# A change to a kernel

A Trainium2 kernel in raw Bass. Each change is traced through the code before it is run; then its result is given, and at the end why.

## The inputs

From the reference program:

~~~python
kernel_name = 'mk_adaln_d2_jaxref_r8_f4f94f'
~~~

The reference program's inputs, by name, type and shape:

~~~text
L0_attn_hidden_states: float32 [8, 512, 128]
L0_attn_Wq: float32 [128, 1024]
L0_attn_Wk: float32 [128, 256]
L0_attn_Wv: float32 [128, 256]
L0_attn_Wo: float32 [1024, 128]
L0_ffn_gate_w: float32 [8, 128]
L0_ffn_w1: float32 [8, 128, 512]
L0_ffn_w2: float32 [8, 512, 128]
L0_c: float32 [8, 128]
L0_wmod: float32 [128, 768]
L1_attn_w_q: float32 [128, 128]
L1_attn_w_k: float32 [128, 128]
L1_attn_w_v: float32 [128, 128]
L1_attn_w_o: float32 [128, 128]
L1_attn_rel_emb: float32 [65, 8]
L1_ffn_W1: float32 [8, 128, 512]
L1_ffn_b1: float32 [8, 512]
L1_ffn_W2: float32 [8, 512, 128]
L1_ffn_b2: float32 [8, 128]
L1_ffn_Wr: float32 [128, 8]
L1_ffn_br: float32 [8]
L1_c: float32 [8, 128]
L1_wmod: float32 [128, 768]
~~~

## The kernel

This version passes the check below. Parts that the changes do not touch are left out, as marked.

~~~python
from contextlib import ExitStack
import concourse.bass as bass
import numpy as np
from concourse import mybir
F32 = mybir.dt.float32
BF16 = mybir.dt.bfloat16
U32 = mybir.dt.uint32
ALU = mybir.AluOpType
ACT = mybir.ActivationFunctionType
AX = mybir.AxisListType
P = 128
B, S, D = 8, 512, 128
NT = S // P
BANK = 512
H0, KV0, HD0 = 16, 4, 64
PAIRS = H0 // 2
# ... lines 17 to 20 left out
GRP = 4
# ... lines 22 to 24 left out
HALF = 4
EPS = 1e-5
NEG = -1e30
# ... lines 28 to 34 stand in the diff
PARTS_K, PARTS_Q = (0, 0, 1, 1, 0, 2), (0, 1, 0, 1, 2, 0)
ROWS = HD1 * len(PARTS_K)
PARTS_OF_GROUP = ((1, 0, 4), (3, 0, 2), (3, 2, 2), (0, 0, 4), (2, 0, 2), (2, 2, 2))
NP = len(PARTS_OF_GROUP)
NG = H1 // GRP
# ... lines 40 to 42 left out
QUAD = 32
TABLES1 = QUAD + 2 * S + 4 * D + BAND_W + (NCH + 2) * P + P + 1 + HD1
SLOTS = 256
TILES = 2 * B * S // SLOTS + E - 1
TILES_OF = B * S // SLOTS
# ... lines 48 to 52 left out
class Waits:
    def __init__(self, engine):
        self.engine, self.seen = engine, {}
    def wait_ge(self, sem, value):
        if value > self.seen.get(sem.name, 0):
            self.engine.wait_ge(sem, value)
            self.seen[sem.name] = value
# ... lines 60 to 62 left out
    def mark(self, ins):
        self.n += 1
        ins.then_inc(self.sem, 1)
    def wait(self):
        self.waits.wait_ge(self.sem, self.n)
class Step:
    def __init__(self, kind, **of):
        self.kind = kind
        self.of = of
        self.aux = self.pool = self.n = None
    def __getitem__(self, name):
        return self.of[name]
class Order:
    def __init__(self, aux=0, pool=0):
        self.steps, self.aux, self.pool, self.count = [], aux, pool, {}
    def add(self, kind, aux=0, pool=0, **of):
        s = Step(kind, **of)
        s.aux, s.n = self.aux, self.count.get(kind, 0)
        self.aux += aux
        self.pool += pool
        s.pool = self.pool
        self.count[kind] = s.n + 1
        self.steps.append(s)
        return s
# ... lines 87 to 96 left out
def shape_constants():
# ... lines 98 to 100 left out
    out = {
        "rope0": np.stack([np.tile(c0, (P // HD0, 1)), np.tile(s0, (P // HD0, 1))], 1),
        "rope1": np.stack([np.tile(c1, (P // HD1, 1)), np.tile(s1, (P // HD1, 1))], 1),
# ... lines 104 to 106 left out
        "iota": np.tile(np.arange(P, dtype=np.float32), (P, 1)),
# ... lines 108 to 114 left out
    out["table2"] = np.concatenate([
        np.tile(np.arange(E) * B * S + 1, (P, NT)),
        (np.arange(2)[:, None] * B * S + n[None, :] * P).reshape(1, -1) + p[:, None],
        np.tile(np.arange(TILES_OF) * SLOTS, (P, 1)),
        np.tile(np.arange(TILES), (P, 1))], 1).astype(np.float32)
# ... lines 120 to 130 left out
def build(nc, t, out):
    ctx = ExitStack()
    with ctx:
        def sb(name, shape, dt=F32):
            return ctx.enter_context(nc.sbuf_tensor(name, shape, dt))
        def semaphore(name):
            return ctx.enter_context(nc.semaphore(name))
        psum = ctx.enter_context(nc.psum_tensor("psum", [P, 8, BANK], F32))
        xT = sb("xT", [P, B * S])
        ffw = sb("ffw", [P, 2 * E * F])
        w1 = ffw[:, 0:E * F].rearrange("p (e f) -> p e f", e=E)
        w2 = ffw[:, E * F:2 * E * F].rearrange("p (e c d) -> p e c d", e=E, c=FC)
        arena = sb("arena", [P, ARENA])
        ident = sb("ident", [P, P])
# ... lines 145 to 150 stand in the diff
        mod = sb("mod", [P, 2, 6, B])
        modg = sb("modg", [P, 2, 2, 2, B])
        prob = sb("prob", [P, 2, 4 * BANK])
        causal_f = prob[:, 0, 0:P]
        colmax = sb("colmax", [P, 2, BANK])
        rowmax = sb("rowmax", [P, 2, GRP], BF16)
        hT = sb("hT", [P, 2, S])
        rope_a = sb("rope_a", [P, 2, S])
        rope_b = sb("rope_b", [P, 2, S])
        raw = sb("raw", [P, 2, S])
        ctx_sum = sb("ctx_sum", [P, 2, 2, BANK])
# ... lines 162 to 173 left out
        def carve(shape, restart=False):
            if restart:
                Arena.at = 0
            n = int(np.prod(shape))
            a = arena[:, Arena.at:Arena.at + n]
            Arena.at += n
            assert Arena.at <= ARENA, Arena.at
            names = "abcd"[:len(shape)]
            if len(shape) == 1:
                return a
            return a.rearrange(f"p ({' '.join(names)}) -> p {' '.join(names)}",
                               **{k: v for k, v in zip(names, shape)})
# ... lines 186 to 204 stand in the diff
        Arena.at = attention_at
        onehot = carve([NT * E * CAP]).bitcast(BF16).rearrange("p (z n e c) -> p z n e c", z=2, n=NT, e=E)
# ... lines 207 to 299 left out
        def tokens_of(L, which, b):
            tok = xn1 if L else xn[:, b * NT:(b + 1) * NT, :]
            z = b % 2 if L else which == "f"
            return (tok, SC_A, SH_A, z) if which == "a" else (tok, SC_B, SH_B, z)
        def q_repeated(b, h):
# ... lines 305 to 317 stand in the diff
            return a.rearrange("p (h q) -> p h q", q=P)[:, :, c * CH:(c + 1) * CH]
        def probs_of(i):
            r, at = PROB_AT[i]
            return prob1[r][:, at // BANK:at // BANK + i + 1, :]
# ... lines 322 to 325 left out
        def band_round(r, i):
            chunks = [(q, 2 * q + r, 0) for q in range(3)]
            if r < 2:
                chunks.append((3, 6 + r, 0))
            elif i:
                chunks.append((3, r - 2, 1))
            return chunks
# ... lines 333 to 339 stand in the diff
        cm_at, cm_counts = {}, {"v": 0, "a": 0}
        units = []
# ... lines 342 to 344 left out
        cm1_at, cm1_counts = {}, {"v": 0, "a": 0}
        def finish_rotations():
# ... lines 347 to 353 stand in the diff
            if L:
                z = 0
            else:
                turned["n"] += 1
                z = turned["n"] % 2
                if any(p["z"] == z for p in turned["pending"]):
                    finish_rotations()
            s = add("project", aux=1, pool=1 if not L and b == 0 else 2, L=L, what=what, b=b, i=i, z=z,
                    prev=turned["last"][z])
            projected[L, what, b, i] = s
            turned["pending"].append(s)
        def tokens(L, which, b):
            tokened[L, which, b] = add("tokens", aux=1, L=L, which=which, b=b)
        def stat(L, which, b):
            st_of[L, which, b] = add("stat", pool=2, L=L, which=which, b=b)
        def center(L, which, b):
            centered[L, which, b] = add("center", L=L, which=which, b=b)
        def norm(L, which, b):
            normed_h[L, which, b] = add("norm", aux=1, L=L, which=which, b=b)
        def value0(b, half):
            value_of[b, half] = add("value0", aux=1, b=b, half=half)
        def out_proj(b, i):
            out_of[b, i] = add("out_proj", aux=1, b=b, i=i)
        def router0(b):
# ... lines 378 to 393 stand in the diff
            def transposed():
                sel_at[half] = add("sel_transposed", aux=1, half=half)
# ... lines 396 to 402 stand in the diff
                    units.append({"b": b, "q": q, "m": q // 2, "i": i, "k0": k0, "n": len(units)})
            def scores(u):
                add("scores", u=u)
# ... lines 406 to 441 stand in the diff
            for k, f in enumerate(steps):
                side.setdefault(first + k * (last - first + 1) // len(steps), []).append(f)
# ... lines 444 to 474 stand in the diff
            if n == 1:
                before_gather(0)
        for b in range(HALF):
# ... lines 478 to 484 stand in the diff
        slots_transposed = choose.pop()
# ... lines 486 to 539 left out
        def prepare1_steps(b):
            first = prepare1(b)
# ... lines 542 to 555 left out
        def attention1(side):
# ... lines 557 to 566 left out
            def maxima(n):
                if n < UNITS1:
                    add("maxima1", u=units1[n])
# ... lines 570 to 613 left out
        side = {-1: [lambda: qload(0), lambda: qload(1), lambda: value1(0), lambda: qmask(0), lambda: qload(2),
# ... lines 615 to 634 left out
        attention1(side)
        barrier()
# ... lines 637 to 643 stand in the diff
        d_const, d_x0, d_x, d_w0, d_wo, d_ff0, d_w1, d_iota, d_router, d_fill, d_table2 = (
            semaphore(n) for n in ("d_const", "d_x0", "d_x", "d_w0", "d_wo", "d_ff0", "d_w1", "d_iota",
                                   "d_router", "d_fill", "d_table2"))
        d_parts = {w: semaphore(f"d_parts_{w}") for w in ("key", "query")}
        d_qf = semaphore("d_qf")
        d_qraw = [semaphore(f"d_qraw{z}") for z in range(2)]
        d_stack = [{w: semaphore(f"d_stack_{w}{z}") for w in ("key", "query")} for z in range(2)]
# ... lines 651 to 663 left out
        aux_full, aux_drained, pool_done, dve_chain = (
            semaphore(n) for n in ("aux_full", "aux_drained", "pool_done", "dve_chain"))
        x_full, x_loaded, moments_ready, normed, rot_a, swapped, key_rest = (
            semaphore(n) for n in ("x_full", "x_loaded", "moments_ready", "normed", "rot_a", "swapped", "key_rest"))
        scored, colmax_dve, colmax_act, max0_full, max0_done, shifted, prob_ready, ctx_full, ctx_drained, recip = (
            semaphore(n) for n in ("scored", "colmax_dve", "colmax_act", "max0_full", "max0_done", "shifted",
                                   "prob_ready", "ctx_full", "ctx_drained", "recip"))
# ... lines 671 to 695 left out
        with nc.Block() as block:
            @block.sync
            def _(sp):
# ... lines 699 to 716 left out
                for s in order.steps:
# ... lines 718 to 736 left out
                    elif s.kind == "rotated" and s["L"]:
                        b, what = s["b"], s["what"]
# ... lines 739 to 795 left out
            def _(pe):
                w = Waits(pe)
                def mm(o, lhsT, rhs, start, stop=True):
                    return pe.matmul(o, lhsT, rhs, start=start, stop=stop, skip_group_check=True)
# ... lines 800 to 806 left out
                for s in order.steps:
# ... lines 808 to 827 left out
                    elif k == "norm":
                        tok, _, _, _ = tokens_of(s["L"], s["which"], s["b"])
# ... lines 830 to 833 left out
                        ins.then_inc(aux_full, 1)
                    elif k == "project":
# ... lines 836 to 842 left out
                        mm(psum[:, AUX, :], weight, hT[:, b % 2 if L else 0, :], True).then_inc(aux_full, 1)
                    elif k == "value0":
# ... lines 845 to 848 left out
                        ins.then_inc(aux_full, 1)
                    elif k == "scores":
# ... lines 851 to 853 left out
                        w.wait_ge(prob_ready, n - 1)
                        w.wait_ge(x_loaded, B)
                        w.wait_ge(pool_done, max(rotated[0, "query", b, 2 * q].pool, rotated[0, "query", b, 2 * q + 1].pool,
# ... lines 857 to 877 stand in the diff
                                               ident[:, :])
                        ins.then_inc(max0_full, 1)
                    elif k == "shift":
# ... lines 881 to 893 stand in the diff
                        b, m, i, n = (u[x] for x in ("b", "m", "i", "n"))
# ... lines 895 to 905 stand in the diff
                        b, g, i, h0, nh, n = (u[x] for x in ("b", "g", "i", "h0", "nh", "n"))
                        W = nh * P
                        r0 = 64 * (b % 2)
                        w.wait_ge(prob1_ready, n - 1)
                        w.wait_ge(d_stack[b % 2]["key"], stack_value(b))
                        w.wait_ge(d_stack[b % 2]["query"], stack_value(b))
# ... lines 912 to 920 left out
                        for r in range(4):
                            for q, c, before in band_round(r, i):
                                keys = slice(QUAD * q, QUAD * (q + 1))
# ... lines 924 to 937 left out
                    elif k == "shift1":
                        u = s["u"]
                        i, nh, n = u["i"], u["nh"], u["n"]
                        W = nh * P
                        w.wait_ge(max_done, n + 1)
                        for j in range(0, i + 1, BANK // W):
                            nj = min(BANK // W, i + 1 - j)
# ... lines 945 to 950 left out
                    elif k == "bv":
# ... lines 952 to 955 left out
                        for c in range(4 * half, 4 * half + 4):
                            cols = psum[:, BV, (c % 4) * P:(c % 4 + 1) * P]
# ... lines 958 to 983 left out
                    elif k == "out_proj":
                        b, i = s["b"], s["i"]
                        w.wait_ge(pool_done, late_of[b, 2 * KP - 1, i].pool)
# ... lines 987 to 993 stand in the diff
                        for n in range(NT):
                            ins = mm(psum[:, AUX, n * E:(n + 1) * E], hT[:, 1, n * P:(n + 1) * P], gate, start=(n == 0))
                        ins.then_inc(aux_full, 1)
                    elif k == "sel_load":
                        half = s["half"]
                        rows = HALF * E
# ... lines 1000 to 1005 left out
                        ins.then_inc(aux_full, 1)
                    elif k == "sel_transposed":
                        rows = HALF * E
# ... lines 1009 to 1014 left out
                        ins.then_inc(aux_full, 1)
# ... lines 1016 to 1067 left out
                    elif k == "slots":
                        r = s["r"]
                        rows = HALF * E
# ... lines 1071 to 1175 left out
            def _(act):
# ... lines 1177 to 1179 left out
                for s in order.steps:
# ... lines 1181 to 1183 left out
                    elif k == "xload":
                        b = s["b"]
                        w.wait_ge(x_full, b + 1)
                        act.copy(xT[:, b * S:(b + 1) * S], psum[:, b % 4, :]).then_inc(x_loaded, 1)
                    elif k == "tokens":
                        tok, _, _, _ = tokens_of(s["L"], s["which"], s["b"])
                        w.wait_ge(aux_full, s.aux + 1)
                        if s["L"] and s["which"] == "f":
                            act.copy(x_tokens[:, s["b"], :, :], psum[:, AUX, :].rearrange("p (n d) -> p n d", n=NT))
                        act.copy(tok, psum[:, AUX, :].rearrange("p (n d) -> p n d", n=NT)).then_inc(aux_drained, 1)
                    elif k == "norm":
                        L, b = s["L"], s["b"]
                        _, sc_row, sh_row, z = tokens_of(L, s["which"], b)
                        w.wait_ge(mod_ready, 1)
                        w.wait_ge(aux_full, s.aux + 1)
                        act.activation(hT[:, z, :], psum[:, AUX, :], ACT.Identity, scale=mod[:, L, sc_row, b:b + 1],
                                       bias=mod[:, L, sh_row, b:b + 1]).then_inc(aux_drained, 1)
                    elif k == "project":
                        z = s["z"]
                        if s["prev"]:
                            w.wait_ge(pool_done, s["prev"].pool)
                        w.wait_ge(aux_full, s.aux + 1)
                        act.copy(raw[:, z, :], psum[:, AUX, :]).then_inc(aux_drained, 1)
# ... lines 1207 to 1232 stand in the diff
                        w.wait_ge(scored1, n + 1)
                        act.copy(colmax[:, n % 2, :], slot(n)[:, 0:BANK]).then_inc(colmax1_act, 1)
                    elif k == "exp1":
                        u = s["u"]
                        G, i, h0, nh, n = (u[x] for x in ("G", "i", "h0", "nh", "n"))
                        W = nh * P
                        w.wait_ge(bv_full, 4 * G if PROB_AT[i][0] == 0 else 4 * G - 2)
                        w.wait_ge(shifted1, n + 1)
                        act.activation(probs_of(i)[:, :, h0 * P:(h0 + nh) * P],
                                       slot(n)[:, 0:(i + 1) * W].rearrange("p (j c) -> p j c", c=W), ACT.Exp,
                                       scale=HD1 ** -0.5).then_inc(prob1_ready, 1)
                    elif k == "qmask":
                        a, quarter = s["a"], s["quarter"]
                        w.wait_ge(d_w1, W1)
                        w.wait_ge(d_qraw[a % 2], 16 * GRP * (a // 2 + 1))
# ... lines 1248 to 1254 left out
                    elif k == "drain1":
                        G = s["G"]
                        w.wait_ge(folded, fold_of[G, 0, 1].n + 1)
                        if G:
                            w.wait_ge(aux_full, turn_of[G - 1].aux + 1)
                        act.copy(ctx_grp, psum[:, CTX, :]).then_inc(ctx1_drained, 1)
                    elif k == "values":
                        u = s["u"]
                        n = u["n"]
# ... lines 1264 to 1274 stand in the diff
                    elif k == "router0":
                        b = s["b"]
                        w.wait_ge(router_done, b)
                        w.wait_ge(aux_full, s.aux + 1)
                        act.copy(gexp[:, :, :], psum[:, AUX, 0:NT * E].rearrange("p (n e) -> p n e", n=NT)).then_inc(
                            aux_drained, 1)
                        w.wait_ge(r_shift, b + 1)
                        act.activation(gexp[:, :, :], gexp[:, :, :], ACT.Exp).then_inc(r_exp, 1)
                    elif k == "split_prob":
# ... lines 1284 to 1286 left out
                        act.copy(prob_parts[:, :, bs, :, 0], prob_tok[:, :, bs, :]).then_inc(split_cast, 1)
                        w.wait_ge(pool_done, s.pool - 1)
                        act.copy(prob_parts[:, :, bs, :, 1], prob_rest[:, :, bs, :]).then_inc(split_cast, 1)
                    elif k == "before_gather":
                        b = s["b"]
                        z = b % 2
                        tok = xn[:, b * NT:(b + 1) * NT, :].rearrange("p n d -> p (n d)")
                        w.wait_ge(aux_drained, drained(normed_h[0, "f", b]))
                        w.wait_ge(gathered, 2 * (b - 1))
                        act.copy(parts[z][:, 0, :], tok).then_inc(parts_cast, 1)
                        w.wait_ge(pool_done, s.pool - 1)
                        act.copy(parts[z][:, 1, :], tok).then_inc(parts_cast, 1)
# ... lines 1299 to 1314 left out
                    elif k == "gains":
                        w.wait_ge(aux_full, s.aux + 1)
                        act.copy(gain[:, 4 * s["half"]:4 * s["half"] + 4, :],
                                 psum[:, AUX, :].rearrange("p (b d) -> p b d", b=4)).then_inc(aux_drained, 1)
                    elif k == "hrow":
                        b = s["b"]
                        w.wait_ge(d_sent[b % 2], 16 * 2 * NT * (b // 2))
                        w.wait_ge(aux_full, s.aux + 1)
# ... lines 1323 to 1339 left out
            @block.vector
            def _(dve):
# ... lines 1342 to 1347 stand in the diff
                w.wait_ge(mod_exp, 1)
                chain.mark(dve.tensor_scalar(mod_e[:, :, :], mod_e[:, :, :], 1.0, None, ALU.add))
                chain.wait()
                chain.mark(dve.reciprocal(mod_e[:, :, :], mod_e[:, :, :]))
# ... lines 1352 to 1373 left out
                for s in order.steps:
# ... lines 1375 to 1377 left out
                    elif k == "stat":
                        L, which, b = s["L"], s["which"], s["b"]
                        tok, _, _, _ = tokens_of(L, which, b)
# ... lines 1381 to 1391 left out
                    elif k == "center":
                        L, which, b = s["L"], s["which"], s["b"]
                        tok, _, _, _ = tokens_of(L, which, b)
# ... lines 1395 to 1399 left out
                    elif k == "project" and not s["L"] and s["b"] == 0:
# ... lines 1401 to 1403 left out
                        if s["prev"]:
                            w.wait_ge(pool_done, s["prev"].pool)
                        dve.tensor_tensor(rope_a[:, z, :], raw[:, z, :], rope0[:, 0, :], ALU.mult).then_inc(rot_a, 1)
                    elif k == "rotated":
                        z = s["z"]
                        w.wait_ge(pool_done, s["of"].pool)
                        if s["L"] == 0 and s["b"] == 0:
                            w.wait_ge(rot_a, s["of"].n + 1)
                        dve.stream_shuffle(raw[:, z, :], rope_b[:, z, :], SWAP).then_inc(swapped, 1)
                        if s["L"] and s["what"] == "key":
                            w.wait_ge(swapped, s.n + 1)
                            w.wait_ge(pool_done, s["prev"].pool)
                            dve.scalar_tensor_tensor(rest, rope_a[:, z, :], rel0_col[:, 0:1], raw[:, z, :],
                                                     ALU.add, ALU.add).then_inc(key_rest, 1)
                    elif k == "scores":
                        u = s["u"]
                        i, n = u["i"], u["n"]
# ... lines 1421 to 1428 stand in the diff
                        w.wait_ge(max0_full, n + 1)
                        w.wait_ge(shifted, n - 1)
                        dve.tensor_reduce(rowmax[:, n % 2, :], psum[:, CTX, :].rearrange("p (h k) -> p h k", h=GRP),
                                          AX.X, ALU.max).then_inc(max0_done, 1)
# ... lines 1433 to 1439 stand in the diff
                        w.wait_ge(aux_full, s.aux + 1)
                        dve.scalar_tensor_tensor(xT[:, cols], psum[:, AUX, 0:P], mod[:, 0, GA_A, b:b + 1], xT[:, cols],
                                                 ALU.mult, ALU.add).then_inc(aux_drained, 1)
                    elif k == "router0":
# ... lines 1444 to 1457 left out
                    elif k.startswith("sel_"):
                        half = s["half"]
                        rows = HALF * E
                        area = scratch[half]
                        pw, work, sel, eq, cum = (area[0:rows, i * S:(i + 1) * S] for i in range(5))
# ... lines 1463 to 1566 left out
                    elif k == "scores1" and s["u"]["i"]:
                        u = s["u"]
                        i, n = u["i"], u["n"]
                        W = u["nh"] * P
# ... lines 1571 to 1723 left out
                for t2 in range(TILES):
# ... lines 1725 to 1729 left out
                    dve.tensor_tensor(y_sum[:, t2 % 2, :, :],
                                      psum[:, 6 + t2 % 2, 0:SLOTS].rearrange("p (s d) -> p s d", d=D),
                                      pack[:, t2 % PACKS, 2 * F + FC:PACK].unsqueeze(1).to_broadcast(
                                          [P, SLOTS // P, D]), ALU.add).then_inc(y2_drained, 1)
# ... lines 1734 to 1751 left out
            def _(pool):
                w = Waits(pool)
                chain = Chain(w, pool_done)
# ... lines 1755 to 1769 stand in the diff
                        chain.mark(pool.tensor_scalar(moments[:, :, 1], moments[:, :, 1], EPS, None, ALU.add))
                        chain.wait()
                        chain.mark(pool.tensor_tensor(rstd[:, :], moments[:, :, 1], minus_half[:, :], ALU.pow))
                    elif k == "project":
# ... lines 1774 to 1782 left out
                    elif k == "rotated":
                        L, what, b, i, z = (s[x] for x in ("L", "what", "b", "i", "z"))
                        w.wait_ge(swapped, s.n + 1)
                        if L == 0:
                            if b == 0:
# ... lines 1788 to 1796 stand in the diff
                                w.wait_ge(key_rest, b + 1)
                                whole = rest
                            else:
                                whole = qf
# ... lines 1801 to 1803 left out
                            w.wait_ge(d_parts[what], 16 * b)
# ... lines 1805 to 1812 left out
                    elif k == "late":
# ... lines 1814 to 1825 stand in the diff
                        bs = slice(half * HALF, (half + 1) * HALF)
# ... lines 1827 to 1834 left out
                    elif k == "before_gather":
                        b = s["b"]
                        z = b % 2
                        tok = xn[:, b * NT:(b + 1) * NT, :].rearrange("p n d -> p (n d)")
# ... lines 1839 to 1858 left out
                for t2 in range(TILES):
                    z = t2 % SENT
                    w.wait_ge(y2_ready, t2 + 1)
                    for h in range(SLOTS // P):
                        pool.indirect_dma_start(
                            y_dram, bass.IndirectOffsetOnAxis(ap=got[:, z, h, D:D + 1].bitcast(U32), axis=0),
                            y_out[:, z, h, :], None, bounds_check=2 * B * S - 1, oob_is_err=False).then_inc(
                                d_y[z], 16)
def kernel(**inputs):
# ... lines 1868 to 1878 stand in the diff
        "band": a["L1_attn_rel_emb"][band_index()].transpose(0, 2, 1).reshape(P, BAND_W),
        "pack": np.concatenate([
            a["L1_ffn_W1"], a["L1_ffn_W2"].reshape(E, FC, P, D).transpose(0, 2, 1, 3).reshape(E, P, F),
            a["L1_ffn_b1"].reshape(E, FC, P).transpose(0, 2, 1),
            np.broadcast_to(a["L1_ffn_b2"][:, None, :], (E, P, D))], 2)[[*range(E), E - 1]],
# ... lines 1884 to 1896 left out
~~~

## The check

Each version is built for the chip and then run in the instruction-level simulator with its race detector on. The run must end, and the outputs must be finite and agree with the reference within bounds. A version can fail by a data race, a semaphore race, a deadlock, NaN or inf, wrong values, a read of memory that it has not written, or a refusal by the build. The simulator fills memory that was never written with NaN and refuses most reads of bytes that still belong to an earlier tile.

## Change 1, to the kernel above

~~~diff
--- before.py
+++ after.py
@@ -28,7 +28,8 @@
 BAND_E0 = P + CH
 BAND_W = BAND_E0 + P
 KP = KV0 // 2
-AQ = 2 * P
+VW = KV0 * HD0
+CW = 3 * P
 NU = H0 // GRP * NT
 MAX, BV, AUX, CTX = 4, 5, 6, 7
 BACKS = 4
@@ -145,6 +146,7 @@
         ident_bf = sb("ident_bf", [P, P], BF16)
         neg_ident = sb("neg_ident", [P, P], BF16)
         ones_bf = sb("ones_bf", [P, P], BF16)
+        ones_col = sb("ones_col", [P, QUAD])
         causal = sb("causal", [P, P], BF16)
         modc = sb("modc", [P, 2, B])
         mod_e = sb("mod_e", [P, 2, B])
@@ -186,19 +188,21 @@
         xn = carve([B * NT, D], restart=True)
         wo = carve([PAIRS, D])
         gate = carve([E])
-        ctxT = carve([PAIRS, S])
+        ctxT = [None, carve([PAIRS, S])]
         attention_at = Arena.at
         wq = carve([D * H0 * HD0 // P])
         wk = carve([KP * P])
         wv = carve([KV0 * HD0])
         rope0 = carve([2, S])
         kq = ffw[:, :]
+        ctxT[0] = carve([PAIRS, S])
         qT = [carve([PAIRS, S]), kq[:, 0:PAIRS * S].rearrange("p (a s) -> p a s", a=PAIRS)]
-        kT = [carve([KP, S]), kq[:, PAIRS * S:(PAIRS + KP) * S].rearrange("p (m s) -> p m s", m=KP)]
-        v_ones = [carve([NT, KV0, P]) for _ in range(2)]
+        kq = kq[:, PAIRS * S:].rearrange("p (c r) -> p c r", c=4)
+        k_pad = [[carve([KP, S]), kq[:, par, 0:KP * S].rearrange("p (m s) -> p m s", m=KP)] for par in range(2)]
+        v0 = [kq[:, 2 + z, :].rearrange("p (n d) -> p n d", n=NT) for z in range(2)]
         select_at = Arena.at
         assert select_at + 5 * S + 9 <= ARENA
-        wmod = ctxT.rearrange("p a s -> p (a s)")[:, 0:12 * D].rearrange("p (a s) -> p a s", a=2)
+        wmod = ctxT[1].rearrange("p a s -> p (a s)")[:, 0:12 * D].rearrange("p (a s) -> p a s", a=2)
         carve([B * NT, D], restart=True)
         hid0 = carve([2, FC, 4 * CAP])
         assert Arena.at <= attention_at
@@ -305,13 +309,9 @@
             a = q_dram[b, HD1 * h:HD1 * (h + 1), :]
             return bass.AP(a.tensor, a.offset, [[0, CH], [S, HD1], [1, S]])
         def scores_of(u):
-            i, k0 = u["i"], u["k0"]
-            banks = 1 + i // 2
-            a = psum[:, k0:k0 + 2 * banks, :].rearrange("p (z k) c -> p z (k c)", z=2)[:, :, 0:(i + 1) * AQ]
-            return a.rearrange("p z (j c) -> p z j c", c=AQ)
+            return psum[:, u["k0"]:u["k0"] + u["i"] + 1, :]
         def prob_of(u):
-            a = prob[:, u["n"] % 2, 0:2 * (u["i"] + 1) * AQ]
-            return a.rearrange("p (z j c) -> p z j c", z=2, c=AQ)
+            return prob[:, u["n"] % 2, 0:(u["i"] + 1) * BANK].rearrange("p (j c) -> p j c", c=BANK)
         def slot(n):
             return psum[:, 2 * (n % 2):2 * (n % 2) + 2, :].rearrange("p k c -> p (k c)")
         def chunk(a, c):
@@ -333,7 +333,7 @@
         def band_slice(c):
             e0 = BAND_E0 - CH * c if c < NCH else BAND_E0 - P - CH * (c - NCH)
             return band[:, e0:e0 + P]
-        order = Order(pool=2)
+        order = Order(pool=3)
         add = order.add
         st_of, centered, normed_h, tokened = {}, {}, {}, {}
         projected, rotated, value_of, out_of, routed, late_of, late_at = {}, {}, {}, {}, {}, {}, {}
@@ -347,7 +347,7 @@
             while turned["pending"]:
                 p = turned["pending"].pop(0)
                 L, what, b, i, z = (p[k] for k in ("L", "what", "b", "i", "z"))
-                n_pool = (4 if what == "key" else 5) if L else 1
+                n_pool = (4 if what == "key" else 5) if L else (2 if what == "key" else 1)
                 s = add("rotated", pool=n_pool, L=L, what=what, b=b, i=i, z=z, of=p, prev=turned["last"][z])
                 rotated[L, what, b, i] = turned["last"][z] = s
         def project(L, what, b, i):
@@ -378,16 +378,14 @@
             routed[b] = add("router0", aux=1, b=b)
         def prepare0(b):
             first = [lambda: stat(0, "a", b), lambda: center(0, "a", b), lambda: norm(0, "a", b)]
-            keys = [lambda i=i: project(0, "key", b, i) for i in range(KP)]
-            queries = [lambda i=i: project(0, "query", b, i) for i in range(PAIRS)]
-            return (first + [keys[0], *queries[0:4], lambda: value0(b, 0), lambda: value0(b, 1)],
-                    [keys[1], *queries[4:]])
+            for i in range(KP):
+                first.append(lambda i=i: project(0, "key", b, i))
+            for i in range(PAIRS):
+                first.append(lambda i=i: project(0, "query", b, i))
+            return first + [lambda: value0(b, 0), lambda: value0(b, 1)]
         def finish0(b):
-            def tok_stat():
-                tokens(0, "f", b)
-                stat(0, "f", b)
             return ([lambda i=i: out_proj(b, i) for i in (3, 1, 2, 0)] +
-                    [tok_stat, lambda: center(0, "f", b), lambda: norm(0, "f", b), lambda: router0(b)])
+                    [lambda: tokens(0, "f", b), lambda: stat(0, "f", b), lambda: center(0, "f", b), lambda: norm(0, "f", b), lambda: router0(b)])
         def select(half):
             def load():
                 add("sel_load", aux=1, half=half)
@@ -396,7 +394,7 @@
             return ([load] + [lambda r=r: add("sel_eight", half=half, r=r) for r in range(CAP // 8)] +
                     [lambda k=k: add(k, half=half) for k in ("sel_threshold", "sel_choice", "sel_slots")] +
                     [transposed])
-        def attention(order_of_units, side, end):
+        def attention(order_of_units, first, side, late_side, end):
             st = units
             for b in range(B):
                 for q, i, k0 in order_of_units:
@@ -406,36 +404,31 @@
                 by = "v" if u["i"] else "a"
                 cm_counts[by] += 1
                 cm_at[u["n"]] = (by, cm_counts[by])
-            def maxima(u):
-                add("maxima", u=u)
-            def values(u):
-                add("values", u=u)
             def late(u):
                 late_of[u["b"], u["q"], u["i"]] = late_at[u["n"]] = add("late", pool=1, u=u)
-            for f in side.get(-1, []):
+            for f in first:
                 f()
                 finish_rotations()
             scores(st[0])
-            maxima(st[0])
+            add("maxima", u=st[0])
             scores(st[1])
             for n, u in enumerate(st):
                 add("shift", u=u)
                 add("exp", u=u)
-                if n:
-                    values(st[n - 1])
-                work = side.get(n, [])
-                for f in work[0:len(work) // 2]:
+                for f in side.get(n, []):
                     f()
                 if n + 1 < len(st):
-                    maxima(st[n + 1])
+                    add("maxima", u=st[n + 1])
                 if n + 2 < len(st):
                     scores(st[n + 2])
+                if n:
+                    add("values", u=st[n - 1])
                 finish_rotations()
-                for f in work[len(work) // 2:]:
-                    f()
                 if n:
                     late(st[n - 1])
-            values(st[-1])
+                for f in late_side.get(n, []):
+                    f()
+            add("values", u=st[-1])
             end()
             late(st[-1])
         def spread_steps(side, steps, first, last):
@@ -444,31 +437,39 @@
         def barrier():
             add("barrier")
         add("xload", b=0)
-        first, rest0 = prepare0(0)
+        prepare_steps = [prepare0(b) for b in range(B)]
+        STAT, CENTER, NORM, K0, K1, Q0, V0 = 0, 1, 2, 3, 4, 5, 5 + PAIRS
         def all_x():
             for b in range(1, B):
                 add("xload", b=b)
-        side = {-1: first + [all_x, lambda: add("constant_parts", pool=1)]}
+        side, late_side = {}, {}
         for b in range(B):
+            n = b * NU
+            for k, step in ((1, K1), (2, Q0 + 4), (3, Q0 + 5), (5, Q0 + 6), (6, Q0 + 7)):
+                side.setdefault(n + k, []).append(prepare_steps[b][step])
+            if b + 1 < B:
+                for k, step in ((7, NORM), (9, V0 + 1), (10, K0), (11, Q0), (13, Q0 + 2), (14, Q0 + 3)):
+                    side.setdefault(n + k, []).append(prepare_steps[b + 1][step])
+                for k, step in ((4, STAT), (5, CENTER), (8, V0), (11, Q0 + 1)):
+                    late_side.setdefault(n + k, []).append(prepare_steps[b + 1][step])
             if b:
-                for k, f in enumerate(finish0(b - 1)):
-                    side.setdefault(b * NU + k, []).append(f)
-            for k, f in enumerate(rest0):
-                side.setdefault(b * NU + k, []).append(f)
-            if b + 1 < B:
-                first, rest0 = prepare0(b + 1)
-                for k, f in zip((1, 2, *range(6, 15)), first):
-                    side.setdefault(b * NU + k, []).append(f)
+                out0, out1, out2, out3, tok, stat_f, center_f, norm_f, router = finish0(b - 1)
+                for k, f in ((0, out0), (4, out1), (8, out2), (12, out3), (15, norm_f)):
+                    side.setdefault(n + k, []).append(f)
+                for k, f in ((12, tok), (13, stat_f), (14, center_f), (15, router)):
+                    late_side.setdefault(n + k, []).append(f)
             if b == HALF + 1:
-                spread_steps(side, select(0), b * NU, (b + 2) * NU - 1)
+                spread_steps(late_side, select(0), n, n + 2 * NU - 1)
+        first = prepare_steps[0]
+        first = [*first[STAT:K1], *first[Q0:Q0 + 4], *first[V0:], all_x, lambda: add("constant_parts", pool=2)]
         order0 = [(q, i, k0) for q in range(2 * KP) for i, k0 in ((3, 0), (1, 4), (2, 0), (0, 4))]
-        attention(order0, side, barrier)
+        attention(order0, first, side, late_side, barrier)
         def split_prob(half):
             split_at[half] = add("split_prob", pool=2, half=half)
         def before_gather(b):
             parts_at[b] = add("before_gather", pool=2, b=b)
         last_steps = finish0(B - 1)
-        for n, f in enumerate(last_steps[0:5]):
+        for n, f in enumerate(last_steps[0:6]):
             f()
             if n == 0:
                 split_prob(0)
@@ -478,7 +479,7 @@
             if b + 1 < HALF:
                 before_gather(b + 1)
             add("gather", b=b)
-            for f in last_steps[5 + b:6 + b]:
+            for f in last_steps[6 + b:7 + b]:
                 f()
         choose = select(1)
         choose.pop(0)()
@@ -637,7 +638,6 @@
         for _, f in route2(B - 1):
             f()
         UNITS = B * NU
-        constants_of = [s for s in order.steps if s.kind == "constant_parts"]
         v_constants = [s for s in order.steps if s.kind == "v_constants"][0]
         POOL_KINDS = ("constant_parts", "stat", "project", "rotated", "late", "split_prob", "before_gather",
                       "v_constants")
@@ -857,21 +857,18 @@
                                                  rotated[0, "key", b, m].pool))
                         for j in range(i + 1):
                             for par in range(2):
-                                rows = slice(HD0 * par, HD0 * (par + 1))
-                                mm(scores_of(u)[:, par, j, :].rearrange("p (a q) -> p a q", a=2),
-                                   kT[z][rows, m, j * P:(j + 1) * P], qT[z][rows, 2 * q:2 * q + 2, i * P:(i + 1) * P],
-                                   start=(j % 2 == 0))
+                                mm(scores_of(u)[:, j, 256 * par:256 * (par + 1)].rearrange("p (a q) -> p a q", a=2),
+                                   k_pad[par][z][:, m, j * P:(j + 1) * P],
+                                   qT[z][:, 2 * q:2 * q + 2, i * P:(i + 1) * P], start=(par == 0))
                         w.wait_ge(consts_ready, 1)
-                        for par in range(2):
-                            ins = mm(scores_of(u)[:, par, i, :], ident_bf[:, :],
-                                     causal[:, :].unsqueeze(1).to_broadcast([P, 2, P]), False)
-                        ins.then_inc(scored, 1)
+                        mm(scores_of(u)[:, i, :], ident_bf[:, :],
+                           causal[:, :].unsqueeze(1).to_broadcast([P, GRP, P]), False).then_inc(scored, 1)
                     elif k == "maxima":
                         u = s["u"]
                         n = u["n"]
                         by, value = cm_at[n]
                         w.wait_ge(colmax_ready[by], value)
-                        w.wait_ge(ctx_drained, n - 1)
+                        w.wait_ge(ctx_drained, n - 2)
                         w.wait_ge(max0_done, n)
                         for h in range(GRP):
                             ins = pe.transpose(psum[:, CTX, h * P:(h + 1) * P], colmax[:, n % 2, h * P:(h + 1) * P],
@@ -881,13 +878,10 @@
                         u = s["u"]
                         i, n = u["i"], u["n"]
                         w.wait_ge(max0_done, n + 1)
-                        for h in range(GRP):
-                            par, a = divmod(h, 2)
-                            for j in range(0, i + 1, 2):
-                                nj = min(2, i + 1 - j)
-                                ins = mm(scores_of(u)[:, par, j:j + nj, a * P:(a + 1) * P],
-                                         rowmax[:, n % 2, h:h + 1].to_broadcast([P, P]),
-                                         neg_ident[:, :].unsqueeze(1).to_broadcast([P, nj, P]), False)
+                        for j in range(i + 1):
+                            for h in range(GRP):
+                                ins = mm(scores_of(u)[:, j, h * P:(h + 1) * P],
+                                         rowmax[:, n % 2, h:h + 1].to_broadcast([P, P]), neg_ident[:, :], False)
                         ins.then_inc(shifted, 1)
                     elif k == "values":
                         u = s["u"]
@@ -895,11 +889,14 @@
                         w.wait_ge(prob_ready, n + 1)
                         w.wait_ge(aux_drained, drained(value_of[b, 1]))
                         w.wait_ge(ctx_drained, n)
-                        w.wait_ge(max0_done, min(n + 2, UNITS))
-                        for par in range(2):
-                            for j in range(i + 1):
-                                ins = mm(psum[:, CTX, par * AQ:(par + 1) * AQ], v_ones[b % 2][:, j, 2 * m + par, :],
-                                         prob_of(u)[:, par, j, :], start=(par + j == 0))
+                        w.wait_ge(max0_done, min(n + 3, UNITS))
+                        for j in range(i + 1):
+                            for c in range(3):
+                                for h in range(GRP):
+                                    d0 = HD0 * (2 * m + h // 2) + QUAD * c
+                                    ins = mm(psum[QUAD * h:QUAD * (h + 1), CTX, c * P:(c + 1) * P],
+                                             v0[b % 2][:, j, d0:d0 + QUAD] if c < 2 else ones_col[:, :],
+                                             prob_of(u)[:, j, h * P:(h + 1) * P], start=(j + c == 0))
                         ins.then_inc(ctx_full, 1)
                     elif k == "scores1":
                         u = s["u"]
@@ -987,7 +984,7 @@
                         w.wait_ge(d_wo, WO)
                         w.wait_ge(aux_drained, s.aux)
                         for p in range(PAIRS):
-                            ins = mm(psum[:, AUX, 0:P], wo[:, p, :], ctxT[:, p, i * P:(i + 1) * P], start=(p == 0))
+                            ins = mm(psum[:, AUX, 0:P], wo[:, p, :], ctxT[b % 2][:, p, i * P:(i + 1) * P], start=(p == 0))
                         ins.then_inc(aux_full, 1)
                     elif k == "router0":
                         w.wait_ge(aux_drained, max(s.aux, drained(normed_h[0, "f", s["b"]])))
@@ -1207,26 +1204,22 @@
                     elif k == "value0":
                         b, half = s["b"], s["half"]
                         w.wait_ge(aux_full, s.aux + 1)
-                        w.wait_ge(pool_done, 2 if b % 2 == 0 else constants_of[0].pool)
                         if b >= 2:
                             w.wait_ge(ctx_full, (b - 1) * NU)
-                        act.copy(v_ones[b % 2][:, 2 * half:2 * half + 2, :, 0:HD0],
-                                 psum[:, AUX, :].rearrange("p (n k d) -> p n k d", n=2, k=KV0)).then_inc(aux_drained, 1)
+                        act.copy(v0[b % 2][:, 2 * half:2 * half + 2, :],
+                                 psum[:, AUX, :].rearrange("p (n d) -> p n d", n=2)).then_inc(aux_drained, 1)
                     elif k == "scores" and s["u"]["i"] == 0:
                         u = s["u"]
                         n = u["n"]
                         w.wait_ge(max0_full, n - 1)
                         w.wait_ge(scored, n + 1)
-                        act.copy(colmax[:, n % 2, :].rearrange("p (z c) -> p z c", z=2),
-                                 scores_of(u)[:, :, 0, :]).then_inc(colmax_act, 1)
+                        act.copy(colmax[:, n % 2, :], scores_of(u)[:, 0, :]).then_inc(colmax_act, 1)
                     elif k == "exp":
                         u = s["u"]
                         n = u["n"]
                         w.wait_ge(ctx_full, n - 1)
                         w.wait_ge(shifted, n + 1)
-                        act.activation(prob_of(u).rearrange("p z j c -> p z (j c)"),
-                                       scores_of(u).rearrange("p z j c -> p z (j c)"), ACT.Exp,
-                                       scale=HD0 ** -0.5).then_inc(prob_ready, 1)
+                        act.activation(prob_of(u), scores_of(u), ACT.Exp, scale=HD0 ** -0.5).then_inc(prob_ready, 1)
                     elif k == "scores1" and s["u"]["i"] == 0:
                         n = s["u"]["n"]
                         w.wait_ge(max_full, n - 1)
@@ -1264,11 +1257,7 @@
                         w.wait_ge(ctx_full, n + 1)
                         if n >= 2:
                             w.wait_ge(pool_done, late_at[n - 2].pool)
-                        for par in range(2):
-                            rows, cols = slice(HD0 * par, HD0 * (par + 1)), slice(AQ * par, AQ * (par + 1))
-                            act.copy(ctx_sum[rows, 0, n % 2, 0:AQ], psum[0:HD0, CTX, cols])
-                            ins = act.copy(ctx_sum[rows, 1, n % 2, 0:AQ], psum[HD0:P, CTX, cols])
-                        ins.then_inc(ctx_drained, 1)
+                        act.copy(ctx_sum[:, 0, n % 2, 0:CW], psum[:, CTX, 0:CW]).then_inc(ctx_drained, 1)
                     elif k == "back1":
                         w.wait_ge(aux_full, s.aux + 1)
                         act.copy(ctx1T, psum[:, AUX, :]).then_inc(aux_drained, 1)
@@ -1342,6 +1331,7 @@
                 w = Waits(dve)
                 chain = Chain(w, dve_chain)
                 dve.memset(ones_bf[:, :], 1.0)
+                dve.memset(ones_col[:, :], 1.0)
                 w.wait_ge(d_const, CONST)
                 dve.tensor_copy(ident_bf[:, :], ident[:, :])
                 dve.tensor_scalar(neg_ident[:, :], ident[:, :], -1.0, None, ALU.mult)
@@ -1421,8 +1411,7 @@
                         if i:
                             w.wait_ge(max0_full, n - 1)
                             w.wait_ge(scored, n + 1)
-                            dve.tensor_reduce(colmax[:, n % 2, :].rearrange("p (z c) -> p z c", z=2),
-                                              scores_of(u).rearrange("p z j c -> p z c j"),
+                            dve.tensor_reduce(colmax[:, n % 2, :], scores_of(u).rearrange("p j c -> p c j"),
                                               AX.X, ALU.max).then_inc(colmax_dve, 1)
                     elif k == "maxima":
                         n = s["u"]["n"]
@@ -1433,7 +1422,7 @@
                     elif k == "late":
                         n = s["u"]["n"]
                         w.wait_ge(ctx_drained, n + 1)
-                        dve.reciprocal(ctx_sum[:, 1, n % 2, 0:AQ], ctx_sum[:, 1, n % 2, 0:AQ]).then_inc(recip, 1)
+                        dve.reciprocal(ctx_sum[:, 0, n % 2, 2 * P:CW], ctx_sum[:, 0, n % 2, 2 * P:CW]).then_inc(recip, 1)
                     elif k == "out_proj":
                         b, i = s["b"], s["i"]
                         cols = slice(b * S + i * P, b * S + (i + 1) * P)
@@ -1755,15 +1744,17 @@
                 def after_last(ins):
                     chain.mark(ins)
                 chain.mark(pool.memset(minus_half[:, :], -0.5))
-                chain.wait()
-                chain.mark(pool.memset(v_ones[0][:, :, :, HD0:P], 1.0))
+                for par in range(2):
+                    chain.wait()
+                    chain.mark(pool.memset(k_pad[par][0][HD0 * (1 - par):HD0 * (2 - par), :, :], 0.0))
                 for s in order.steps:
                     k = s.kind
                     if k == "barrier":
                         meet_all(pool, s)
                     elif k == "constant_parts":
-                        chain.wait()
-                        chain.mark(pool.memset(v_ones[1][:, :, :, HD0:P], 1.0))
+                        for par in range(2):
+                            chain.wait()
+                            chain.mark(pool.memset(k_pad[par][1][HD0 * (1 - par):HD0 * (2 - par), :, :], 0.0))
                     elif k == "stat":
                         chain.wait()
                         w.wait_ge(moments_ready, s.n + 1)
@@ -1788,9 +1779,15 @@
                                 w.wait_ge(rot_a, s["of"].n + 1)
                             if b >= 2:
                                 w.wait_ge(scored, (b - 1) * NU)
-                            whole = (kT if what == "key" else qT)[b % 2][:, i, :]
-                            chain.wait()
-                            chain.mark(pool.tensor_tensor(whole, rope_a[:, z, :], raw[:, z, :], ALU.add))
+                            if what == "key":
+                                for par in range(2):
+                                    rows = slice(HD0 * par, HD0 * (par + 1))
+                                    chain.wait()
+                                    chain.mark(pool.tensor_tensor(k_pad[par][b % 2][rows, i, :], rope_a[rows, z, :],
+                                                                  raw[rows, z, :], ALU.add))
+                            else:
+                                chain.wait()
+                                chain.mark(pool.tensor_tensor(qT[b % 2][:, i, :], rope_a[:, z, :], raw[:, z, :], ALU.add))
                         else:
                             which = 0 if what == "key" else 1
                             if what == "key":
@@ -1814,12 +1811,12 @@
                         u = s["u"]
                         b, q, i, n = (u[x] for x in ("b", "q", "i", "n"))
                         w.wait_ge(recip, n + 1)
-                        if b:
-                            w.wait_ge(aux_full, out_of[b - 1, i].aux + 1)
-                        chain.wait()
-                        chain.mark(pool.tensor_tensor(ctxT[:, 2 * q:2 * q + 2, i * P:(i + 1) * P],
-                                                      ctx_sum[:, 0, n % 2, 0:AQ].rearrange("p (a q) -> p a q", a=2),
-                                                      ctx_sum[:, 1, n % 2, 0:AQ].rearrange("p (a q) -> p a q", a=2),
+                        if b >= 2:
+                            w.wait_ge(aux_full, out_of[b - 2, i].aux + 1)
+                        chain.wait()
+                        chain.mark(pool.tensor_tensor(ctxT[b % 2][:, 2 * q:2 * q + 2, i * P:(i + 1) * P],
+                                                      ctx_sum[:, 0, n % 2, 0:2 * P].rearrange("p (c q) -> p c q", c=2),
+                                                      ctx_sum[:, 0, n % 2, 2 * P:CW].unsqueeze(1).to_broadcast([P, 2, P]),
                                                       ALU.mult))
                     elif k == "split_prob":
                         half = s["half"]
@@ -1868,11 +1865,12 @@
     import concourse.bacc as bacc
     from concourse.bass_utils import run_bass_kernel_spmd
     a = {k: np.ascontiguousarray(v) for k, v in inputs.items()}
-    heads = np.arange(H0).reshape(KP, 2, H0 // KV0).transpose(0, 2, 1).reshape(-1)
-    by_pairs = (heads[:, None] * HD0 + np.arange(HD0)).reshape(-1)
+    rows = np.arange(H0 * HD0).reshape(KP, 2, 2, 2, 2, QUAD)
+    by_pairs = rows.transpose(0, 2, 3, 1, 4, 5).reshape(-1)
+    by_quads = rows.transpose(0, 2, 4, 1, 3, 5).reshape(-1)
     arrays = {
         "x": a["L0_attn_hidden_states"], "Wq": a["L0_attn_Wq"][:, by_pairs], "Wk": a["L0_attn_Wk"],
-        "Wv": a["L0_attn_Wv"], "Wo": a["L0_attn_Wo"][by_pairs], "gateT": a["L0_ffn_gate_w"].T, "L0_w1": a["L0_ffn_w1"], "L0_w2": a["L0_ffn_w2"],
+        "Wv": a["L0_attn_Wv"], "Wo": a["L0_attn_Wo"][by_quads], "gateT": a["L0_ffn_gate_w"].T, "L0_w1": a["L0_ffn_w1"], "L0_w2": a["L0_ffn_w2"],
         "L0_cT": a["L0_c"].T, "L0_wmod": a["L0_wmod"], "L1_cT": a["L1_c"].T, "L1_wmod": a["L1_wmod"],
         "w_qT": a["L1_attn_w_q"].T, "w_kT": a["L1_attn_w_k"].T, "w_vT": a["L1_attn_w_v"].T,
         "w_oT": a["L1_attn_w_o"].T, "rel_emb": a["L1_attn_rel_emb"],
~~~

### Trace

1. Inventory.
- Constants: `AQ` goes; `VW`, `CW` = 384 arrive. `ones_col` is new, [128, 32] F32.
- Arena: `ctxT` becomes a pair; `kT` becomes `k_pad[par][z]`; `v_ones` becomes `v0[z]` inside `ffw`. `wmod` aliases `ctxT[1]`.
- `scores_of`/`prob_of`: one bank per key block j, four heads per bank.
- Pool counts: initial 3, L0 key rotation 2, `constant_parts` 2.
- `attention`: `values(n-1)` moves after `maxima(n+1)` and `scores(n+2)`; `late_side` is new; preparation is rescheduled.
- PE: scores, maxima wait, shift, values, out_proj. ACT: value0, colmax, exp, drain. DVE: memset, reduce, reciprocal. Pool: memsets, rotated, late.
- Host: `by_pairs` is rewritten and `by_quads` is new for Wo.

2. Space. `kq[:, PAIRS*S:]` is split in four, and `v0` views a quarter as [4, d]. The copy from `psum[:, AUX, :]` gives [128, 2, 256], so d must be 256, each quarter 1024, and `ffw` 8192 words, meaning E*F = 4096. E and F are left out. The quarter then also equals `KP*S` = 1024. In the arena the old sum to `select_at` is 9216+E+2560+4096+1024+4096 = 20992+E. The new one is 9216+E+2560+4096+4096+2048 = 22016+E, a growth of 1024 words. ARENA is not printed, so `assert select_at + 5 * S + 9 <= ARENA` stays a residual risk.

3. Do the padded keys hold data everywhere? Pool writes rows `HD0*(1-par):HD0*(2-par)`: 64:128 for par 0 and 0:64 for par 1. Rotation writes `rows` 0:64 for par 0 and 64:128 for par 1, so the halves complement each other. For z=0 the memsets are marks 2 and 3; for z=1 they are in `constant_parts`, before any b=1 rotation in the chained Pool order. PE waits for the key's `.pool`, which counts both marks (pool=2). The totals match: 1+2 = 3 initially, 2 and 2 afterwards.

4. Scores. Unit 0 (i=3, k0=0) uses banks 0 to 3, unit 1 uses 4 and 5, unit 2 uses 0 to 2, unit 3 uses bank 4. Per j, par 0 has start and writes columns 0:256; par 1 has no start and writes 256:512. The Trainium skill's PSUM page says that a starting matmul clears the whole bank's bits on its quadrants, so par 1 overwrites. The causal matmul and each shift matmul then add on set bits. The reuse of banks by n+2 waits `prob_ready, n - 1` in its own index, which is exp of its unit minus 2. That closes it. xload uses banks 0 to 3, but `x_loaded, B` precedes scores.

5. Head order. Column 256*par + 128*a is head slot h = 2par+a. `rows` has axes (m, par, qq, a, c, 32), and 2^5*32 = 1024. `by_pairs` gives pair 4m+2qq+a with rows 64par+32c+d, agreeing with `2*q:2*q+2`. Values place h on partitions 32h and c in columns cP, and V columns are 64(2m+h//2)+32c. So ctxT pair 2q+c, row 64par+32a+d, is exactly `by_quads` (m, qq, c, par, a, d). Numerics agree.

6. Values in CTX. With j=0, c=0, each h starts its own quadrant; c=1 and c=2 find clear bits there and overwrite; j=1 onward adds. Could one h clear another's sum? Zero regions are per quadrant, so no. Outputs at 0/32/64/96 are column tiles with K=128, which that engine allows, and different column tiles may share a bank. c=2 with `ones_col` (32 columns) gives the sum on 32 partitions, so no cross-partition move is needed. The DVE reciprocal covers 256:384, and Pool broadcasts it over c. Pool reads only SBUF.

7. `ones_col` is written first on DVE. PE reads it after `max0_done`, raised by much later DVE instructions on the strict FIFO, and after `consts_ready`, whose increment line is left out.

8. CTX sharing under the new order. At step n PE runs maxima(n+1), scores(n+2), values(n-1). Maxima(n+1) waits `ctx_drained` >= n-1, the drain of values(n-2), the last user. Values(n-1) waits `max0_done` >= n+2, which is the reduce of n+1. First trip: maxima(1) waits -1 for the drain; step 1 maxima(2) waits 0; values(0) then waits `max0_done` 3. Middle, n=20: maxima(21) waits 19, values(19) waits 22. Last, n=127: values(126) waits min(129, 128) = 128, and values(127) waits 128, which maxima(127) gives. ACT reading and DVE reading never overlap in bank 7.

9. Cycle search. ACT order in step n: exp(n), colmax copy of n+2, drain of n-1. The copy waits `scored` n+3, issued by PE before values(n-1). DVE does maxima(n+1), the reduce of n+2, then late(n-1). Scores(n+2) waits exp(n), already ahead on ACT. Exp(n) waits `ctx_full` n-1, meaning values(n-2), issued in step n-1. Drain(n-1) waits late(n-3). Everything points backward; no cycle.

10. Preparation schedule. Indices: 0 stat, 1 center, 2 norm, 3 K0, 4 K1, 5..12 queries, 13 and 14 values; the named constants match. Unit 8 of a block has scores at step 6, with K1 and Q4, Q5 at 1 to 3. Unit 12 at step 10 needs Q6, Q7 at 5 and 6. Next block's unit 0 scores at step 14 need K0 (10), Q0 (11), and Q1, projected late in 11 and rotated in 12. Unit 4 at step 2 needs Q2, Q3 (13, 14). `norm` at 7 overwrites hT[0] after Q7 at 6: ACT waits its own `aux_full`, which follows those matmuls. Stat and center pairs (4, 5) and (13, 14) do not interleave.

11. out_proj(b-1). i=3 at step 0 needs late of unit 12, issued at step 13 of the previous block. i=0 at step 12 needs unit 15's late, issued at step 0. tokens late in 12 follows. The tail has nine steps: 0:6, then 6, 7, 8. All run.

12. Double `ctxT`. Late(b) waits out_proj(b-2, i), the earlier reader of that buffer, issued in block b-1. Buffer 0 lies in the attention area; out_proj(6) ends in block 7. Buffer 1 serves b=7 after the barrier and sits below `attention_at`. `wmod` is overwritten only from b=1.

13. `v0` reuse: ACT waits `ctx_full, (b-1)*NU`, so values of b-2 are done. PE waits value_of[b, 1]. `v0` now lives in `ffw` until the last values; the wait of the expert weight load is left out. `barrier` follows `values(st[-1])`, so a load behind it would be ordered, but that line cannot be checked. ctx_sum reuse waits `late_at[n - 2].pool`.

14. Operands: exp has [128, i+1, 512] on both sides; prob holds 4*512 for i=3. The moving size is at most 512.

15. Weighing: no printed line gives a fault. Riskiest is values in CTX after the maxima, closed by `max0_done, min(n + 3, UNITS)` and `ctx_drained, n - 2`. Residual risks are ARENA and the `ffw` load, both unseen. The forecast is a pass.

Verdict before the run: it passes the check (chance of passing: 80 in 100).

### Result

The version passed the check. It also gave the right result on a Trainium2 chip.

## Why change 1 passed

A near version deadlocked:

~~~text
DeadlockException: Deadlock detected!
simulate(): machine quiescent with 45 timeline(s) still parked — deadlock:
  core 0 I-1767: parked on SemWait { wait: SyncWait { sync_type: semaphore, id: 193, ant_name: Some("ctx_drained"), wait_mode: sem_ge_imm, wait_value: Some(1), wait_reg: None }, receive_overhead_ns: 29 }
  core 0 I-21061: parked on SemWait { wait: SyncWait { sync_type: semaphore, id: 185, ant_name: Some("scored"), wait_mode: sem_ge_imm, wait_value: Some(4), wait_reg: None }, receive_overhead_ns: 8 }
[cut]
~~~

From that version to this one:

~~~diff
--- before.py
+++ after.py
@@ -869,5 +869,5 @@
                         by, value = cm_at[n]
                         w.wait_ge(colmax_ready[by], value)
-                        w.wait_ge(ctx_drained, n - 1)
+                        w.wait_ge(ctx_drained, n - 2)
                         w.wait_ge(max0_done, n)
                         for h in range(GRP):
~~~

The most fragile place is bank `CTX`, shared by the transposes of "maxima" and the sums of "values". By the code's emission order, step 1 puts `add("maxima", u=st[n + 1])` and `scores(st[n + 2])` before `add("values", u=st[n - 1])`. PE therefore meets maxima(2), scores(3), then values(0).

In the near version maxima(2) waits `ctx_drained` >= 2 - 1 = 1. That is the drain of values(0), which stands behind it on the same queue. The message shows I-1767 parked on `ctx_drained` at 1, and I-21061 on `scored` at 4. The latter is likely ACT's colmax copy for unit 3, with i = 0, waiting `n + 1` for the scores stuck behind maxima(2). The message gives semaphores and values, not engines.

`w.wait_ge(ctx_drained, n - 2)` asks 0 at unit 2, and in general the drain of unit n-3. Its values are already issued, and it is the last values group to use the bank before maxima(n). So the wait can be met and is still strong enough. `max0_done, n` covers DVE's read of the previous maxima, and `max0_done, min(n + 3, UNITS)` holds values(n) until the reduce of maxima(n+2) is done. The rule comes from the code; the message confirms its breach.

The trace in hindsight. The forecast was right. Step 8 decided it: maxima(n+1) needs n-1 drains, values(n-1) needs `max0_done` n+2, and the trips at 1, 20 and 127 recount correctly. Step 9 supports it with the ACT and DVE order.

Step 2 left ARENA open, and the pass settles that the assertion holds. Step 13 rested on the unseen weight load into `ffw`, and step 7 on the unseen increment of `consts_ready`; the simulator and chip runs met no failure there, though the lines stay unprinted.

To carry over. When "maxima" is moved ahead of "values" on one in-order queue, recount each wait between them for the first units: it must name only a drain whose producer is already issued, yet still cover the bank's last earlier user.
